# A change to a kernel

A Trainium2 kernel in raw Bass. Each change is traced through the code before it is run; then its result is given, and at the end why.

## The inputs

From the reference program:

~~~python
kernel_name = 'mk_seq_postln_d2_jaxref_r4_2f2ebc'
~~~

The reference program's inputs, by name, type and shape:

~~~text
L0_attn_x: float32 [8, 512, 256]
L0_attn_past_kv: float32 [16, 16, 16]
L0_attn_W_qkv: float32 [256, 768]
L0_attn_gn_weight: float32 [16]
L0_attn_gn_bias: float32 [16]
L0_ffn_W_fc: float32 [1024, 256]
L0_ffn_ln_w: float32 [1024]
L0_ffn_ln_b: float32 [1024]
L0_ffn_W_proj: float32 [256, 1024]
L1_attn_Wq: float32 [256, 256]
L1_attn_Wk: float32 [256, 256]
L1_attn_Wv: float32 [256, 256]
L1_attn_lambda_params: float32 [4]
L1_attn_g1: float32 [256]
L1_attn_g2: float32 [16]
L1_attn_g3: float32 [256]
L1_attn_W1: float32 [256, 256]
L1_attn_W2: float32 [256, 256]
L1_ffn_w_router: float32 [256, 8]
L1_ffn_wi: float32 [8, 256, 1024]
L1_ffn_wo: float32 [8, 1024, 256]
~~~

## The kernel

This version passes the check below. Parts that the changes do not touch are left out, as marked.

~~~python
from contextlib import ExitStack
import numpy as np
import concourse.bass as bass
from concourse import mybir
F32 = mybir.dt.float32
F32R = mybir.dt.float32r
BF16 = mybir.dt.bfloat16
I32 = mybir.dt.int32
U32 = mybir.dt.uint32
ALU = mybir.AluOpType
ACT = mybir.ActivationFunctionType
AX = mybir.AxisListType
P = 128
BATCH, SEQ, DIM = 8, 512, 256
TOKENS = BATCH * SEQ
TILES = TOKENS // P
TPB = SEQ // P
KD = DIM // P
HEADS, HD = 16, 16
HPK = P // HD
HID = 1024
NH = HID // P
# ... lines 23 to 33 left out
EXPERTS, CAP, TOPK, MGROUPS = 8, 160, 2, 2
TPG = TILES // MGROUPS
ROWS = MGROUPS * CAP
SLOTS = EXPERTS * ROWS
# ... lines 38 to 57 left out
    parts["first"] = np.tile(EXPERTS - np.arange(EXPERTS), (P, 1))
    parts["base"] = np.tile(np.arange(EXPERTS) * ROWS, (P, 1))
# ... lines 60 to 68 left out
LAYER0_CONSTS = ("block", "decay", "qdecay", "kdecay", "tiledecay", "even", "odd")
CONSTS, WHERE = constant_table(LAYER0_CONSTS, False)
CONSTS0, WHERE0 = constant_table(LAYER0_CONSTS, True)
class Signal:
    def __init__(self, net, ctx, name, head=0):
        self.sem = ctx.enter_context(net.nc.semaphore(name))
        self.head = head
        net.signals.append(self.sem)
        if head:
            net.nc.sync.sem_inc(self.sem, head)
    def after(self, count):
        return count + self.head
class Steps:
    def __init__(self, sem):
        self.sem, self.base, self.k = sem, 0, 0
    def done(self, more=0):
        self.k += more
        return self.base + self.k
    def enter(self, i, per):
        self.entry, self.per = self.base + self.k, per
        self.base, self.k = self.entry + i * per, 0
    def leave(self, times):
        assert self.k == self.per, (self.k, self.per)
        self.base, self.k = self.entry + times * self.per, 0
class Net:
    def __init__(self, nc, ctx, args):
        self.nc, self.args, self.ctx = nc, args, ctx
        self.sb = lambda name, shape, dt=F32: ctx.enter_context(nc.sbuf_tensor(name, shape, dt))
# ... lines 97 to 99 left out
        self.x_res = self.sb("x_res", [P, TILES, DIM])
# ... lines 101 to 103 left out
        self.xe_dram = nc.dram_tensor("xe_dram", [SLOTS, DIM], F32).ap()
        self.ye_dram = nc.dram_tensor("ye_dram", [SLOTS + 1, DIM], F32).ap()
        self.att_res = self.sb("att_res", [P, TILES, DIM])
        self.lg = self.sb("lg", [P, TILES, EXPERTS])
        self.gates = self.sb("gates", [P, TOPK, TILES])
        self.idx_back = self.sb("idx_back", [P, TILES, TOPK], U32)
        self.const = self.sb("const", [P, CONSTS.shape[1]])
        self.table = {}
# ... lines 112 to 114 left out
        self.wqkvT = self.projections.enter_context(nc.sbuf_tensor("wqkvT", [P, KD, 3 * DIM], F32))
# ... lines 116 to 124 left out
        self.signals = []
# ... lines 126 to 128 left out
def retention(net, ctx):
    nc, a = net.nc, net.args
    def sb(name, shape, dt=F32):
        return ctx.enter_context(nc.sbuf_tensor("r_" + name, shape, dt))
    def ps(name, shape):
        return ctx.enter_context(nc.psum_tensor("r_" + name, shape, F32))
    def sig(name, head=0):
        return Signal(net, ctx, "r_" + name, head)
    w, pkv_raw, w_in = net.w, net.pkv_raw, net.w0_in
# ... lines 138 to 141 left out
    two = range(2)
# ... lines 143 to 192 left out
    cleared = sig("cleared")
# ... lines 194 to 205 left out
    block = ctx.enter_context(nc.Block())
    @block.sync
    def _(sp):
        with sp.Fori(0, BATCH) as b:
            for t in range(TPB):
                sp.wait_ge(x_turned.sem, x_turned.after(b * TPB + (t + 1 - 4)))
                sp.wait_ge(x_kept.sem, x_kept.after(b * TPB + (t + 1 - 4)))
                sp.dma_start(xin[t][:, :], x_rows[bass.ds(b * TPB + t, 1), :, :].rearrange("a p d -> (a p) d"))\
                    .then_inc(x_in[t].sem, 16)
# ... lines 215 to 233 left out
        steps = Steps(pool_step.sem)
# ... lines 235 to 453 left out
        steps = Steps(dve_step.sem)
# ... lines 455 to 500 left out
        scale, shift, tmp = (gaff[:, j, :] for j in range(3))
# ... lines 502 to 521 left out
        def flat(i):
            return net.x_res[:, bass.ds(i, 1), :].rearrange("p a d -> p (a d)")
# ... lines 524 to 569 left out
def rstd_of(pool, steps, out, var, eps, net, scale=1.0):
# ... lines 571 to 574 left out
def staggered(eng, count, front, back, steps=None, per=0):
# ... lines 576 to 587 left out
def batches(eng, body, steps=None, per=0):
    body(0, 0, False, True)
    with eng.Fori(0, BATCH // 2 - 1) as i:
        if steps:
            steps.enter(i, 2 * per)
        for p in range(2):
            body(2 * i + 1 + p, 1 - p, True, True)
        if steps:
            steps.leave(BATCH // 2 - 1)
    body(BATCH - 1, 1, True, False)
def tile_of(net, i):
    return net.x_res[:, bass.ds(i, 1), :].rearrange("p a d -> p (a d)")
class Phase:
    def __init__(self, net, ctx, prefix):
        self.net, self.ctx, self.prefix = net, ctx, prefix
    def sb(self, name, shape, dt=F32):
        return self.ctx.enter_context(self.net.nc.sbuf_tensor(f"{self.prefix}_{name}", shape, dt))
    def ps(self, name, shape):
        return self.ctx.enter_context(self.net.nc.psum_tensor(f"{self.prefix}_{name}", shape, F32))
    def sig(self, name, head=0):
        return Signal(self.net, self.ctx, f"{self.prefix}_{name}", head)
def prepare(net, ctx):
    nc, a = net.nc, net.args
    ph = Phase(net, ctx, "w")
# ... lines 612 to 625 left out
    sums, total, quant, turned, taken, step = (ph.sig(n) for n in ("sums", "total", "quant", "turned", "taken", "step"))
    banks = []
    for n in range(5):
        dst = net.wqkvT[:, :, n * DIM:(n + 1) * DIM] if n < 3 else (net.w1T, net.w2T)[n - 3][:, :, :]
# ... lines 630 to 644 left out
    block = ctx.enter_context(nc.Block())
# ... lines 646 to 658 left out
        for dst, src in ((net.gnw, "L0_attn_gn_weight"), (net.gnb, "L0_attn_gn_bias")):
# ... lines 660 to 665 left out
    def _(act):
        for n in range(SQUARES):
            dst = banks[n][1]
            act.wait_ge(turned.sem, turned.after(n + 1))
            nc.scalar.activation(dst, shaped(bank_of(n), dst), ACT.Copy).then_inc(taken_act.sem, 1)
    @block.vector
    def _(dve):
        steps = Steps(step.sem)
# ... lines 674 to 703 left out
            ins = dve.tensor_scalar(b_cols[:, c, :], net.table["ones"], lnb[:, c:c + 1], None, ALU.mult)
# ... lines 705 to 716 left out
        pe.matmul(pM[:, :], net.table["ones"], absum[:, :], start=True, stop=True).then_inc(total.sem, 1)
        for n, (blocks, _) in enumerate(banks):
# ... lines 719 to 736 left out
def ternary_ffn(net, ctx):
    nc = net.nc
    ph = Phase(net, ctx, "f")
    two, four = range(2), range(4)
# ... lines 741 to 745 left out
    acc = [ph.sb(f"acc{i}", [P, SEQ]) for i in two]
# ... lines 747 to 751 left out
    pY = ph.ps("pY", [P, TPB, 512])
# ... lines 753 to 756 left out
    y_taken, var_ready, rs_ready, xb_ready = ph.sig("y_taken", TPB), ph.sig("var_ready"), ph.sig("rs_ready"), ph.sig("xb_ready")
    rows_ready, yrs_ready, step, pool_step = ph.sig("rows_ready", 1), ph.sig("yrs_ready"), ph.sig("step"), ph.sig("pool_step")
    nc.all_engine_barrier()
    block = ctx.enter_context(nc.Block())
    @block.gpsimd
    def _(pool):
        steps = Steps(pool_step.sem)
        def base(b):
            pool.wait_ge(rows_ready.sem, rows_ready.after(b))
            pool.sem_inc(net.passed_pool, 1)
            pool.tensor_tensor(xb[:, :, :], net.x_res[:, bass.ds(b * TPB, TPB), :],
                               net.u0[:, :].rearrange("p (a d) -> p a d", a=1).broadcast_to([P, TPB, DIM]), ALU.add)\
                .then_inc(xb_ready.sem, 1)
# ... lines 770 to 775 left out
        def add(b, p, c):
# ... lines 777 to 783 left out
        def body(b, p, before, behind):
            if before:
                base(b - 1)
            for c in range(1, NH):
                if c == 7 and before:
                    outer(b - 1)
                add(b, p, c)
                if c == 1 and before:
                    inner(b - 1)
# ... lines 793 to 797 left out
    def _(act):
# ... lines 799 to 815 left out
        def body(b, p, before, behind):
            for c in range(NH):
                gelu(b, c)
                if c or before:
                    square(b if c else b - 1, (c - 1) % NH)
                if behind:
                    if c == 0:
                        act.sem_inc(net.passed_act, 1)
                        copy(b + 1)
                    if c in (4, 6):
                        take(b + 1, 1 - p, (c - 4) // 2)
# ... lines 827 to 832 left out
    def _(pe):
# ... lines 834 to 868 left out
        def body(b, p, before, behind):
            for c in range(NH):
                up(b, p, c)
                if c >= 2:
                    down(b, c - 2)
                elif before:
                    down(b - 1, c + NH - 2)
                    if c == 1:
                        sums(b - 1, 1 - p)
                if behind and c in (3, 5):
                    turn(b + 1, 1 - p, (c - 3) // 2)
# ... lines 880 to 886 left out
    def _(dve):
        steps = Steps(step.sem)
# ... lines 889 to 912 left out
        def rows(b, t):
            if t == 0:
                dve.wait_ge(rs_ready.sem, rs_ready.after(b + 1))
                dve.wait_ge(xb_ready.sem, xb_ready.after(b + 1))
            dve.scalar_tensor_tensor(out=y[:, t, :], in0=y[:, t, :], scalar=rs[:, t:t + 1], in1=xb[:, t, :],
                                     op0=ALU.mult, op1=ALU.add).then_inc(steps.sem, 1)
            dve.wait_ge(steps.sem, steps.done(1))
            dve.bn_stats(yst[:, t, :], y[:, t, :]).then_inc(steps.sem, 1)
            dve.wait_ge(steps.sem, steps.done(1))
            dve.sem_inc(net.passed, 1)
            ins = dve.bn_aggr(ymv[:, t, :], yst[:, t, :])
            if t == TPB - 1:
                ins.then_inc(rows_ready.sem, 1)
# ... lines 926 to 931 left out
        def body(b, p, before, behind):
            for c in range(NH):
                divide(b, c)
                if before:
                    if c == 1:
                        take(b - 1)
                    if 3 <= c < 7:
                        rows(b - 1, c - 3)
                    if c == 7:
                        norm(b - 1)
                if behind and c in (4, 6):
                    low(b + 1, 1 - p, (c - 4) // 2)
# ... lines 944 to 950 left out
def attention_inputs(net, ctx):
    nc, a = net.nc, net.args
    ph = Phase(net, ctx, "q")
    two = range(2)
# ... lines 955 to 974 left out
    step, pool_step = ph.sig("step"), ph.sig("pool_step")
# ... lines 976 to 979 left out
    block = ctx.enter_context(nc.Block())
# ... lines 981 to 997 left out
    def _(pool):
        steps = Steps(pool_step.sem)
        def front(b, p):
            pool.wait_ge(ssq_ready.sem, ssq_ready.after(b + 1))
            rstd_of(pool, steps, rs[p][:, :], ssq[p][:, :], RMS_EPS, net, 1.0 / DIM).then_inc(rs_ready.sem, 1)
        def body(b, p, before, behind):
            if behind:
                front(b + 1, 1 - p)
            for n in range(ITEMS):
                m = ITEMS * b + n
                pool.wait_ge(full_ready.sem, full_ready.after(m + 1))
                pool.wait_ge(third_ready.sem, third_ready.after(m + 1 - 3))
                pool.tensor_tensor(rest[n % 3][:, :, :, :], full[n % 3][:, :, :, :], part(p, n, 0), ALU.subtract).then_inc(rest_ready.sem, 1)
        front(0, 0)
        batches(pool, body, steps, 1)
    @block.scalar
    def _(act):
# ... lines 1015 to 1035 left out
        def body(b, p, before, behind):
# ... lines 1037 to 1054 left out
    def _(pe):
# ... lines 1056 to 1063 left out
        def body(b, p, before, behind):
            first = isinstance(b, int) and b == 0
# ... lines 1066 to 1083 left out
    def _(dve):
        steps = Steps(step.sem)
# ... lines 1086 to 1108 left out
        def body(b, p, before, behind):
            dve.wait_ge(stored[p].sem, stored[p].after(48 * (b // 2) if isinstance(b, int) else 24 * (b - p)))
            for n in range(ITEMS):
                m = ITEMS * b + n
                dst = full[n % 3][:, :, :, :].rearrange("p t g w -> p (t g w)")
# ... lines 1114 to 1141 left out
def per_token_attention(net, ctx):
    nc, a = net.nc, net.args
    ph = Phase(net, ctx, "t")
    two = range(2)
# ... lines 1146 to 1163 left out
        ph.sig(n, 4) for n in ("a_made", "o_made", "first_ready", "rest_ready", "second_ready", "third_ready"))
    o_taken, w_made, w_act, w_dve = (ph.sig(n, 4) for n in ("o_taken", "w_made", "w_act", "w_dve"))
    squared, sums_ready, root_ready, scaled, es_ready, er_ready = (
        ph.sig(n) for n in ("squared", "sums_ready", "root_ready", "scaled", "es_ready", "er_ready"))
    step = ph.sig("step")
# ... lines 1169 to 1172 left out
    block = ctx.enter_context(nc.Block())
    @block.sync
    def _(sp):
# ... lines 1176 to 1180 left out
        def rows(dst, src, u, s, diagonal, sig):
            for j in range(GROUPS):
                to = dst[j * HD:(j + 1) * HD, j * HD:(j + 1) * HD, :, :] if diagonal else dst[j * HD:(j + 1) * HD, :, :, :]
                sp.dma_start(to.rearrange("p h s w -> p h (s w)"),
                             src[:, :, bass.ds(u * GROUPS + j, 1), s, :, :].rearrange("e h t s w -> e (h t) (s w)")).then_inc(sig.sem, 16)
# ... lines 1186 to 1199 left out
    def _(pool):
        pool.memset(zeroed(kb, 1), 0.0).then_inc(cleared_k.sem, 1)
        pool.memset(zeroed(vb, 1), 0.0).then_inc(cleared_v.sem, 1)
        def split(u, c):
            n = CH * u + c
            pool.wait_ge(first_ready.sem, first_ready.after(n + 1))
            pool.wait_ge(third_ready.sem, third_ready.after(n + 1 - 2))
            pool.tensor_tensor(rest[c % 2][:, :, :], rest[c % 2][:, :, :], at[c % 2][:, 0, :, :], ALU.subtract).then_inc(rest_ready.sem, 1)
            pool.wait_ge(second_ready.sem, second_ready.after(n + 1))
            pool.tensor_tensor(at[c % 2][:, 2, :, :], rest[c % 2][:, :, :], at[c % 2][:, 1, :, :], ALU.subtract).then_inc(third_ready.sem, 1)
        with pool.Fori(0, UNITS) as u:
            for c in range(CH):
                split(u, c)
# ... lines 1213 to 1263 left out
    def _(act):
# ... lines 1265 to 1289 left out
        def row_roots(u):
# ... lines 1291 to 1296 left out
            nc.scalar.activation(er[:, :], es[:, :], ACT.Sqrt, bias=net.table["rmseps"], scale=1.0 / DIM).then_inc(er_ready.sem, 1)
# ... lines 1298 to 1317 left out
    def _(dve):
        steps = Steps(step.sem)
# ... lines 1320 to 1325 left out
        def inverse(root, mean_sq_scale, sums, out):
            dve.reciprocal(out, root).then_inc(steps.sem, 1)
            dve.wait_ge(steps.sem, steps.done(1))
            dve.tensor_scalar(root, sums, mean_sq_scale, RMS_EPS, ALU.mult, ALU.add).then_inc(steps.sem, 1)
# ... lines 1330 to 1334 left out
            dve.tensor_scalar(root, root, -0.5, 1.5, ALU.mult, ALU.add).then_inc(steps.sem, 1)
# ... lines 1336 to 1343 left out
        def head_sums(u):
            dve.wait_ge(squared.sem, squared.after(u + 1))
            dve.tensor_reduce(hs[:, :], sqall[:, :].rearrange("p (g d) -> p g d", d=HD), AX.X, ALU.add).then_inc(sums_ready.sem, 1)
# ... lines 1347 to 1355 left out
        def row_norm(u):
            dve.wait_ge(er_ready.sem, er_ready.after(u + 1))
            inverse(er[:, :], 1.0 / DIM, es[:, :], ey[:, :])
            for j in range(GROUPS):
                dve.tensor_scalar(mrow[:, j, :], g3[:, :], ey[:, j:j + 1], 1.0, ALU.mult, ALU.add).then_inc(steps.sem, 1)
# ... lines 1361 to 1376 left out
        with dve.Fori(1, UNITS) as u:
            steps.enter(u - 1, 6 + 1 + 6 + GROUPS + 1)
            unit(u, True)
            steps.leave(UNITS - 1)
        heads(UNITS - 1)
# ... lines 1382 to 1429 stand in the diff
        def turn(b):
            pe.wait_ge(copied.sem, copied.after(b + 1))
            if not isinstance(b, int) or b:
                pe.wait_ge(aT_ready.sem, aT_ready.after(b))
            for k in range(KD):
                for t in range(TPB):
                    mm = pe.transpose(pX[:, k, t * P:(t + 1) * P], ac[:, t, k * P:(k + 1) * P], net.table["ident"])
# ... lines 1437 to 1445 left out
        def down(b):
            pe.wait_ge(gelued.sem, gelued.after(2 * b + 2))
            for h in two:
                pe.wait_ge(y_taken.sem, y_taken.after(2 * b + h + 1 - 2))
# ... lines 1450 to 1454 left out
        def turn_x(b, k):
            if k == 0:
                pe.wait_ge(xn_ready.sem, xn_ready.after(b + 1))
            pe.wait_ge(xT_ready.sem, xT_ready.after(2 * b + k))
            for t in range(TPB):
                mm = pe.transpose(pZ[:, t * P:(t + 1) * P], xn[:, t, k * P:(k + 1) * P], net.table["ident"])
            mm.then_inc(z_turned.sem, 1)
# ... lines 1462 to 1472 stand in the diff
                turn(b + 1)
            down(b)
            if before:
                turn_x(b - 1, 1)
            if behind:
# ... lines 1478 to 1489 stand in the diff
            act.sem_inc(net.passed_act, 1)
            for t in range(TPB):
                att = net.att_res[:, bass.ds(b * TPB + t, 1), :].rearrange("p a d -> p (a d)")
                ins = nc.scalar.activation(ac[:, t, :], att, ACT.Copy)
# ... lines 1494 to 1497 left out
        def gelu(b):
            for m in two:
                act.wait_ge(h_made.sem, h_made.after(2 * b + m + 1))
                if m == 0 and (not isinstance(b, int) or b):
                    act.wait_ge(y_made.sem, y_made.after(2 * b))
                nc.scalar.activation(hT[:, m, :], pH[m][:, :], ACT.Gelu).then_inc(gelued.sem, 1)
        def take_x(b, k):
# ... lines 1505 to 1511 stand in the diff
                take_x(b - 1, 0)
            if behind:
                take(b + 1)
            if before:
# ... lines 1516 to 1535 stand in the diff
                ins = dve.bn_stats(yst[:, t, :], y[:, t, :])
            ins.then_inc(steps.sem, 1)
            dve.wait_ge(steps.sem, steps.done(1))
            dve.sem_inc(net.passed, 1)
# ... lines 1540 to 1542 left out
        def norm(b):
            dve.wait_ge(yrs_ready.sem, yrs_ready.after(b + 1))
            dve.wait_ge(z_turned.sem, z_turned.after(2 * b))
            for t in range(TPB):
                ins = dve.tensor_scalar(xn[:, t, :], y[:, t, :], ymv[:, t, 0:1], yrs[:, t:t + 1], ALU.subtract, ALU.mult)
            ins.then_inc(xn_ready.sem, 1)
            for t in range(TPB):
                ins = dve.tensor_scalar(tile_of(net, b * TPB + t), y[:, t, :], ymv[:, t, 0:1], yrs[:, t:t + 1], ALU.subtract, ALU.mult)
            ins.then_inc(steps.sem, 1)
            dve.wait_ge(steps.sem, steps.done(1))
# ... lines 1553 to 1702 stand in the diff
    sp.dma_start(net.wo[p][:, :, :], a["L1_ffn_wo"][bass.ds(e, 1), :, :].rearrange("a (k p) n -> p (a k) n", p=P)).then_inc(net.w_in[p].sem, 16)
def experts(net, ctx):
    nc = net.nc
    ph = Phase(net, ctx, "e")
    two = range(2)
    wi, wo, w_in = net.wi, net.wo, net.w_in
    wih, wil = (ph.sb(n, [P, KD, HID], F32R) for n in ("wih", "wil"))
# ... lines 1710 to 1719 left out
        ph.sig(n, 3) for n in ("turned", "x_split", "h_made", "h_high", "h_split", "d_made", "d_act", "d_dve"))
    wi_high, wi_split, wo_high, wo_split, step = (ph.sig(n) for n in ("wi_high", "wi_split", "wo_high", "wo_split", "step"))
    DTILES = [(0, 0, 128), (128, 0, 128), (ROWS - P, P - RTILES[2][1], P)]
    def later(i, n):
        return not isinstance(i, int) or i >= n
    def in_pairs(eng, body, steps=None, per=0):
# ... lines 1726 to 1734 left out
    nc.all_engine_barrier()
    block = ctx.enter_context(nc.Block())
    @block.sync
    def _(sp):
        def front(e, p):
            if later(e, 2):
                sp.wait_ge(d_made.sem, d_made.after(3 * (e - 1)))
            for r, (r0, n) in enumerate(RTILES):
                sp.dma_start(xr[p][0:n, r, :], net.xe_dram[bass.ds(e * ROWS + r0, n), :]).then_inc(x_in[p].sem, 16)
            if later(e, 2):
                load_expert(net, sp, e, p)
        def back(e, p):
            for r, (r0, n) in enumerate(RTILES):
# ... lines 1748 to 1753 left out
                first = DTILES[r][1]
                sp.dma_start(net.ye_dram[bass.ds(e * ROWS + r0, n), :], yo[p][first:first + n, r, :]).then_inc(stored[p].sem, 16)
# ... lines 1756 to 1763 left out
        for p in two:
            sp.wait_ge(stored[p].sem, stored[p].after(48 * EXPERTS // 2))
    @block.tensor
    def _(pe):
# ... lines 1768 to 1775 left out
        def body(e, p, behind):
# ... lines 1777 to 1804 left out
    def _(act):
# ... lines 1806 to 1814 left out
        def body(e, p, behind):
# ... lines 1816 to 1823 left out
            for r in (0, 2):
                first, last = DTILES[r][1:]
# ... lines 1826 to 1833 left out
    def _(dve):
# ... lines 1835 to 1849 left out
        def body(e, p, behind):
# ... lines 1851 to 1866 left out
def combine(net, ctx):
    nc = net.nc
    ph = Phase(net, ctx, "c")
    NB = 8
    NG = 4
# ... lines 1872 to 1877 left out
    ya_used, ymv_ready, yrs_ready, normed, step, pool_step, ones_ready = (
        ph.sig(n, h) for n, h in (("ya_used", NB), ("ymv_ready", 0), ("yrs_ready", 0), ("normed", NB), ("step", 0),
                                  ("pool_step", 0), ("ones_ready", 0)))
    out_rows = net.out.rearrange("b (t p) d -> (b t) p d", p=P)
    nc.all_engine_barrier()
    block = ctx.enter_context(nc.Block())
    @block.gpsimd
    def _(pool):
        steps = Steps(pool_step.sem)
        def gather(b, g):
            n = b * NB + g * NG
            pool.wait_ge(ya_used.sem, ya_used.after(n + NG - NB))
            pool.tensor_copy(idx[g][:, :, :], net.idx_back[:, bass.ds(n, NG), :]).then_inc(steps.sem, 1)
            pool.wait_ge(steps.sem, steps.done(1))
            pool.sem_inc(net.passed_pool, 1)
            for t in range(NG):
                for k in range(TOPK):
                    pool.indirect_dma_start(ya[g * NG + t][k][:, :], None, net.ye_dram[:, :],
                                            bass.IndirectOffsetOnAxis(ap=idx[g][:, t, k:k + 1], axis=0),
                                            bounds_check=SLOTS, oob_is_err=False).then_inc(gathered[g * NG + t].sem, 16)
# ... lines 1898 to 1912 left out
    def _(dve):
        steps = Steps(step.sem)
        def add_rows(b, g):
            for t in range(g * NG, (g + 1) * NG):
# ... lines 1917 to 1919 left out
                src = tile_of(net, i)
                for k in range(TOPK):
                    gate = net.gates[:, k, bass.ds(i, 1)]
# ... lines 1923 to 1925 left out
                    src = y[t][:, :]
                dve.sem_inc(ya_used.sem, 1)
                dve.bn_stats(yst[g][:, t % NG, :], y[t][:, :]).then_inc(steps.sem, 1)
                dve.wait_ge(steps.sem, steps.done(1))
                dve.sem_inc(net.passed, 1)
# ... lines 1931 to 1948 left out
        norm_rows(2 * (TILES // NB) - 1, 1)
    @block.sync
    def _(sp):
        with sp.Fori(0, TILES // NB) as b:
            for t in range(NB):
                i = b * NB + t
                sp.wait_ge(normed.sem, normed.after(i + 1))
# ... lines 1956 to 1962 stand in the diff
        net = Net(nc, whole, args)
        net.out = out
        for phase in PHASES[:phases]:
            net.signals = []
            with ExitStack() as ctx:
                phase(net, ctx)
            if phase is ternary_ffn:
# ... lines 1970 to 1972 left out
            for sem in net.signals:
# ... lines 1974 to 1976 left out
        if shown:
            with ExitStack() as ctx:
                done = ctx.enter_context(nc.semaphore("shown"))
                block = ctx.enter_context(nc.Block())
                src = net.att_res if shown == "att" else net.x_res
                @block.sync
                def _(sp):
                    sp.dma_start(out.rearrange("b (t p) d -> p (b t) d", p=P), src[:, :, :]).then_inc(done, 16)
                    sp.wait_ge(done, 16)
# ... lines 1986 to 1989 left out
def kernel(**inputs):
# ... lines 1991 to 1995 left out
    args = {n: nc.dram_tensor(n, a.shape, mybir.dt.from_np(a.dtype), kind="ExternalInput").ap() for n, a in arrays.items()}
# ... lines 1997 to 1999 left out
~~~

## The check

Each version is built for the chip and then run in the instruction-level simulator with its race detector on. The run must end, and the outputs must be finite and agree with the reference within bounds. A version can fail by a data race, a semaphore race, a deadlock, NaN or inf, wrong values, a read of memory that it has not written, or a refusal by the build. The simulator fills memory that was never written with NaN and refuses most reads of bytes that still belong to an earlier tile.

## Change 1, to the kernel above

~~~diff
--- before.py
+++ after.py
@@ -1382,48 +1382,98 @@
         head_sums(UNITS - 1)
         head_norm(UNITS - 1)
         row_norm(UNITS - 1)
-def attention_mlp(net, ctx):
+def attention_mlp_and_route(net, ctx):
     nc, a = net.nc, net.args
     ph = Phase(net, ctx, "m")
+    net.wi = [net.sb(f"wi{i}", [P, KD, HID]) for i in range(2)]
+    net.wo = [net.sb(f"wo{i}", [P, NH, DIM]) for i in range(2)]
+    own, net.signals = net.signals, []
+    net.w_in = [Signal(net, net.ctx, f"w_in{i}") for i in range(2)]
+    net.signals = own
     two = range(2)
     wr = ph.sb("wr", [P, KD, EXPERTS])
     ac = ph.sb("ac", [P, TPB, DIM])
     aT = ph.sb("aT", [P, KD, SEQ])
     hT = ph.sb("hT", [P, KD, SEQ])
-    s = [ph.sb(f"s{i}", [P, TPB, DIM]) for i in two]
+    s = ph.sb("s", [P, TPB, DIM])
     y, xn = ph.sb("y", [P, TPB, DIM]), ph.sb("xn", [P, TPB, DIM])
     xT = ph.sb("xT", [P, KD, SEQ])
     yst, ymv, yrs = ph.sb("yst", [P, TPB, 6]), ph.sb("ymv", [P, TPB, 2]), ph.sb("yrs", [P, TPB])
     pX = ph.ps("pX", [P, KD, SEQ])
     pH = [ph.ps(f"pH{i}", [P, SEQ]) for i in two]
     pY = [ph.ps(f"pY{i}", [P, 2, DIM]) for i in two]
-    pZ, pL = ph.ps("pZ", [P, SEQ]), ph.ps("pL", [P, TPB, EXPERTS])
+    pZ, pLC = ph.ps("pZ", [P, SEQ]), ph.ps("pLC", [P, 512])
+    pL = pLC[:, 0:TPB * EXPERTS].rearrange("p (t e) -> p t e", e=EXPERTS)
+    pC = pLC[:, TPB * EXPERTS:TPB * EXPERTS + TOPK * TPG * EXPERTS]
     w_in, copied, turned, aT_ready = (ph.sig(n) for n in ("w_in", "copied", "turned", "aT_ready"))
     h_made, gelued, y_made, y_taken = ph.sig("h_made"), ph.sig("gelued"), ph.sig("y_made", 2), ph.sig("y_taken", 2)
     s_ready, mv_ready, yrs_ready, xn_ready = (ph.sig(n) for n in ("s_ready", "mv_ready", "yrs_ready", "xn_ready"))
     z_turned, xT_ready, l_made, l_taken = ph.sig("z_turned", 2), ph.sig("xT_ready", 1), ph.sig("l_made", 1), ph.sig("l_taken", 1)
     step, pool_step = ph.sig("step"), ph.sig("pool_step")
+    lg = net.lg
+    pr, s8, tmp = ph.sb("pr", [P, TILES, EXPERTS]), ph.sb("s8", [P, TILES, EXPERTS]), ph.sb("tmp", [P, TILES, EXPERTS])
+    m1 = ph.sb("m1", [P, TILES])
+    big = [P, MGROUPS, TOPK, TPG, EXPERTS]
+    mask, pos, tot = ph.sb("mask", big), ph.sb("pos", big), ph.sb("tot", big)
+    acc = [ph.sb(f"acc{i}", big) for i in two]
+    posk, row, keep, idxf = (ph.sb(n, big[:-1]) for n in ("posk", "row", "keep", "idxf"))
+    idx_out = ph.sb("idx_out", big[:-1], U32)
+    zeros = ph.sb("zeros", [P, SLOTS // P * DIM])
+    shifted, exped, mask_ready, n_made, n_taken, p_made, p_taken, idx_ready, cleared = (
+        ph.sig(n) for n in ("shifted", "exped", "mask_ready", "n_made", "n_taken", "p_made", "p_taken", "idx_ready", "cleared"))
+    zero_ready, sent = ph.sig("zero_ready"), ph.sig("sent")
+    GB = BATCH // MGROUPS
+    def all_batches(eng, body, steps=None, per=0):
+        body(0, False, True)
+        with eng.Fori(1, GB) as b:
+            if steps:
+                steps.enter(b - 1, per)
+            body(b, True, True)
+            if steps:
+                steps.leave(GB - 1)
+        for b in range(GB, BATCH):
+            body(b, True, b < BATCH - 1)
     nc.all_engine_barrier()
     block = ctx.enter_context(nc.Block())
     @block.sync
     def _(sp):
         sp.dma_start(wr[:, :, :], a["L1_ffn_w_router"].rearrange("(k p) n -> p k n", p=P)).then_inc(w_in.sem, 16)
         sp.wait_ge(w_in.sem, w_in.after(16))
+        sp.wait_ge(zero_ready.sem, zero_ready.after(1))
+        sp.dma_start(net.xe_dram.rearrange("(p r) d -> p (r d)", p=P), zeros[:, :]).then_inc(cleared.sem, 16)
+        sp.dma_start(net.ye_dram[SLOTS:SLOTS + 1, :], zeros[0:1, 0:DIM]).then_inc(cleared.sem, 16)
+        for e in range(2):
+            load_expert(net, sp, e, e)
+        sp.wait_ge(cleared.sem, cleared.after(32))
     @block.gpsimd
     def _(pool):
         steps = Steps(pool_step.sem)
-        def base(b, p):
-            pool.wait_ge(y_taken.sem, y_taken.after(2 * b - 2))
+        def base(b):
+            pool.wait_ge(y_taken.sem, y_taken.after(2 * b))
             pool.sem_inc(net.passed_pool, 1)
-            pool.tensor_tensor(s[p][:, :, :], net.x_res[:, bass.ds(b * TPB, TPB), :], net.att_res[:, bass.ds(b * TPB, TPB), :], ALU.add)\
+            pool.tensor_tensor(s[:, :, :], net.x_res[:, bass.ds(b * TPB, TPB), :], net.att_res[:, bass.ds(b * TPB, TPB), :], ALU.add)\
                 .then_inc(s_ready.sem, 1)
-        def body(b, p, before, behind):
-            if behind:
-                base(b + 1, 1 - p)
+        def send(g, first, last):
+            pool.wait_ge(idx_ready.sem, idx_ready.after(g + 1))
+            pool.wait_ge(cleared.sem, cleared.after(32))
+            for n in range(first, last):
+                k, t = n // TPG, n % TPG
+                pool.indirect_dma_start(net.xe_dram[:, :], bass.IndirectOffsetOnAxis(ap=idx_out[:, g, k, t:t + 1], axis=0),
+                                        net.x_res[:, g * TPG + t, :], None, bounds_check=SLOTS - 1, oob_is_err=False)\
+                    .then_inc(sent.sem, 16)
+        EARLY = 10
+        def body(b, before, behind):
             pool.wait_ge(mv_ready.sem, mv_ready.after(b + 1))
             rstd_of(pool, steps, yrs[:, :], ymv[:, :, 1], LN_EPS, net).then_inc(yrs_ready.sem, 1)
-        base(0, 0)
-        batches(pool, body, steps, 1)
+            if behind:
+                base(b + 1)
+            if isinstance(b, int) and b == BATCH - 2:
+                send(0, 0, EARLY)
+        base(0)
+        all_batches(pool, body, steps, 1)
+        send(0, EARLY, TOPK * TPG)
+        send(1, 0, TOPK * TPG)
+        pool.wait_ge(sent.sem, sent.after(16 * MGROUPS * TOPK * TPG))
     @block.tensor
     def _(pe):
         pe.wait_ge(w_in.sem, w_in.after(16))
@@ -1462,11 +1512,20 @@
         def logits(b):
             pe.wait_ge(xT_ready.sem, xT_ready.after(2 * b + 2))
             pe.wait_ge(l_taken.sem, l_taken.after(b))
+            if isinstance(b, int) and b > GB:
+                pe.wait_ge(p_taken.sem, p_taken.after(1))
             for t in range(TPB):
                 for k in range(KD):
                     mm = pe.matmul(pL[:, t, :], xT[:, k, t * P:(t + 1) * P], wr[:, k, :], start=(k == 0), stop=(k == KD - 1))
             mm.then_inc(l_made.sem, 1)
-        def body(b, p, before, behind):
+        def count(g, kept):
+            pe.wait_ge(mask_ready.sem, mask_ready.after(g + 1))
+            pe.wait_ge(l_taken.sem, l_taken.after(kept))
+            chosen = mask[:, g, :, :, :].rearrange("p k t e -> p (k t e)")
+            pe.matmul(pC, net.table["ones"], chosen, start=True, stop=True).then_inc(n_made.sem, 1)
+            pe.wait_ge(n_taken.sem, n_taken.after(g + 1))
+            pe.matmul(pC, net.table["tri"], chosen, start=True, stop=True).then_inc(p_made.sem, 1)
+        def body(b, before, behind):
             if before:
                 turn_x(b - 1, 0)
             if behind:
@@ -1478,12 +1537,15 @@
                 up(b + 1)
             if before:
                 logits(b - 1)
+            if isinstance(b, int) and b == GB + 1:
+                count(0, GB + 1)
         turn(0)
         up(0)
-        batches(pe, body)
+        all_batches(pe, body)
         turn_x(BATCH - 1, 0)
         turn_x(BATCH - 1, 1)
         logits(BATCH - 1)
+        count(1, BATCH)
     @block.scalar
     def _(act):
         def copy(b):
@@ -1505,7 +1567,11 @@
             act.wait_ge(z_turned.sem, z_turned.after(2 * b + k + 1))
             act.wait_ge(l_made.sem, l_made.after(b))
             nc.scalar.activation(xT[:, k, :], pZ[:, :], ACT.Copy).then_inc(xT_ready.sem, 1)
-        def body(b, p, before, behind):
+        def exp(g):
+            tiles = slice(g * TPG, (g + 1) * TPG)
+            act.wait_ge(shifted.sem, shifted.after(g + 1))
+            nc.scalar.activation(pr[:, tiles, :], lg[:, tiles, :], ACT.Exp).then_inc(exped.sem, 1)
+        def body(b, before, behind):
             if behind:
                 copy(b + 1)
             if before:
@@ -1516,20 +1582,23 @@
                 take_x(b - 1, 1)
             if behind:
                 gelu(b + 1)
+            if isinstance(b, int) and b == GB:
+                exp(0)
         copy(0)
         take(0)
         gelu(0)
-        batches(act, body)
+        all_batches(act, body)
         take_x(BATCH - 1, 0)
         take_x(BATCH - 1, 1)
+        exp(1)
     @block.vector
     def _(dve):
         steps = Steps(step.sem)
-        def rows(b, p):
+        def rows(b):
             dve.wait_ge(s_ready.sem, s_ready.after(b + 1))
             for h in two:
                 dve.wait_ge(y_made.sem, y_made.after(2 * b + h + 1))
-                dve.tensor_tensor(y[:, 2 * h:2 * h + 2, :], pY[h][:, :, :], s[p][:, 2 * h:2 * h + 2, :], ALU.add).then_inc(y_taken.sem, 1)
+                dve.tensor_tensor(y[:, 2 * h:2 * h + 2, :], pY[h][:, :, :], s[:, 2 * h:2 * h + 2, :], ALU.add).then_inc(y_taken.sem, 1)
             for t in range(TPB):
                 if t % 2 == 0:
                     dve.wait_ge(y_taken.sem, y_taken.after(2 * b + t // 2 + 1))
@@ -1553,150 +1622,99 @@
         def keep_logits(b):
             dve.wait_ge(l_made.sem, l_made.after(b + 1))
             dve.tensor_copy(net.lg[:, bass.ds(b * TPB, TPB), :], pL[:, :, :]).then_inc(l_taken.sem, 1)
-        def body(b, p, before, behind):
-            rows(b, p)
+        def choose(g):
+            tiles = slice(g * TPG, (g + 1) * TPG)
+            lgg, prg, s8g, tmpg, m1g = lg[:, tiles, :], pr[:, tiles, :], s8[:, tiles, :], tmp[:, tiles, :], m1[:, tiles]
+            def each(x):
+                return x.rearrange("p (t a) -> p t a", a=1).broadcast_to([P, TPG, EXPERTS])
+            dve.tensor_reduce(m1g, lgg, AX.X, ALU.max).then_inc(steps.sem, 1)
+            dve.wait_ge(steps.sem, steps.done(1))
+            dve.tensor_tensor(lgg, lgg, each(m1g), ALU.subtract).then_inc(shifted.sem, 1)
+            dve.wait_ge(exped.sem, exped.after(g + 1))
+            dve.tensor_reduce(m1g, prg, AX.X, ALU.add).then_inc(steps.sem, 1)
+            dve.wait_ge(steps.sem, steps.done(1))
+            dve.reciprocal(m1g, m1g).then_inc(steps.sem, 1)
+            dve.wait_ge(steps.sem, steps.done(1))
+            dve.tensor_tensor(prg, prg, each(m1g), ALU.mult).then_inc(steps.sem, 1)
+            dve.wait_ge(steps.sem, steps.done(1))
+            first = net.table["first"].rearrange("p (a e) -> p a e", a=1).broadcast_to([P, TPG, EXPERTS])
+            for k in range(TOPK):
+                gate, chosen = net.gates[:, k, tiles], mask[:, g, k, :, :]
+                dve.tensor_reduce(gate, prg, AX.X, ALU.max).then_inc(steps.sem, 1)
+                dve.wait_ge(steps.sem, steps.done(1))
+                dve.tensor_tensor(s8g, prg, each(gate), ALU.is_equal).then_inc(steps.sem, 1)
+                dve.wait_ge(steps.sem, steps.done(1))
+                dve.tensor_tensor(s8g, s8g, first, ALU.mult).then_inc(steps.sem, 1)
+                dve.wait_ge(steps.sem, steps.done(1))
+                dve.tensor_reduce(m1g, s8g, AX.X, ALU.max).then_inc(steps.sem, 1)
+                dve.wait_ge(steps.sem, steps.done(1))
+                dve.tensor_tensor(chosen, s8g, each(m1g), ALU.is_equal).then_inc(steps.sem, 1)
+                dve.wait_ge(steps.sem, steps.done(1))
+                if k < TOPK - 1:
+                    dve.scalar_tensor_tensor(out=prg, in0=chosen, scalar=-2.0, in1=prg, op0=ALU.mult, op1=ALU.add).then_inc(steps.sem, 1)
+                    dve.wait_ge(steps.sem, steps.done(1))
+            dve.sem_inc(mask_ready.sem, 1)
+        def place(g):
+            maskg, posg, totg = mask[:, g, :, :, :], pos[:, g, :, :, :], tot[:, g, :, :, :]
+            def flat(t):
+                return t.rearrange("p k t e -> p (k t e)")
+            def five(t):
+                return t.rearrange("p k t e -> p (k t) e")
+            def four(t):
+                return t[:, g, :, :].rearrange("p k t -> p (k t)")
+            dve.wait_ge(n_made.sem, n_made.after(g + 1))
+            dve.tensor_copy(flat(totg), pC).then_inc(n_taken.sem, 1)
+            dve.wait_ge(n_taken.sem, n_taken.after(g + 1))
+            av = [five(totg)] + [five(t[:, g, :, :, :]) for t in acc]
+            src, dst, dist = 0, 1, 1
+            while dist < TOPK * TPG:
+                dve.tensor_copy(av[dst][:, 0:dist, :], av[src][:, 0:dist, :])
+                dve.tensor_tensor(av[dst][:, dist:, :], av[src][:, dist:, :], av[src][:, 0:TOPK * TPG - dist, :], ALU.add).then_inc(steps.sem, 1)
+                dve.wait_ge(steps.sem, steps.done(1))
+                src, dst, dist = dst, 3 - dst, 2 * dist
+            upto = acc[src - 1][:, g, :, :, :]
+            dve.tensor_tensor(flat(upto), flat(upto), flat(totg), ALU.subtract).then_inc(steps.sem, 1)
+            dve.wait_ge(steps.sem, steps.done(1))
+            dve.wait_ge(p_made.sem, p_made.after(g + 1))
+            dve.tensor_tensor(flat(posg), pC, flat(upto), ALU.add).then_inc(p_taken.sem, 1)
+            dve.wait_ge(p_taken.sem, p_taken.after(g + 1))
+            dve.tensor_tensor(flat(posg), flat(posg), flat(maskg), ALU.mult).then_inc(steps.sem, 1)
+            dve.wait_ge(steps.sem, steps.done(1))
+            dve.tensor_reduce(four(posk), five(posg), AX.X, ALU.add).then_inc(steps.sem, 1)
+            dve.wait_ge(steps.sem, steps.done(1))
+            base = net.table["base"].rearrange("p (a e) -> p a e", a=1).broadcast_to([P, TOPK * TPG, EXPERTS])
+            dve.tensor_tensor(five(posg), five(maskg), base, ALU.mult).then_inc(steps.sem, 1)
+            dve.wait_ge(steps.sem, steps.done(1))
+            dve.tensor_reduce(four(row), five(posg), AX.X, ALU.add).then_inc(steps.sem, 1)
+            dve.wait_ge(steps.sem, steps.done(1))
+            dve.scalar_tensor_tensor(out=four(row), in0=four(row), scalar=float(g * CAP - 1), in1=four(posk),
+                                     op0=ALU.add, op1=ALU.add).then_inc(steps.sem, 1)
+            dve.wait_ge(steps.sem, steps.done(1))
+            dve.tensor_scalar(four(keep), four(posk), float(CAP), None, ALU.is_le).then_inc(steps.sem, 1)
+            dve.wait_ge(steps.sem, steps.done(1))
+            dve.tensor_scalar(four(idxf), four(row), float(SLOTS), None, ALU.subtract).then_inc(steps.sem, 1)
+            dve.wait_ge(steps.sem, steps.done(1))
+            dve.tensor_tensor(four(idxf), four(idxf), four(keep), ALU.mult).then_inc(steps.sem, 1)
+            dve.wait_ge(steps.sem, steps.done(1))
+            dve.tensor_scalar(four(idxf), four(idxf), float(SLOTS), None, ALU.add).then_inc(steps.sem, 1)
+            dve.wait_ge(steps.sem, steps.done(1))
+            dve.tensor_copy(four(idx_out), four(idxf))
+            dve.tensor_copy(net.idx_back[:, g * TPG:(g + 1) * TPG, :].rearrange("p t k -> p k t"), idxf[:, g, :, :]).then_inc(idx_ready.sem, 1)
+        def body(b, before, behind):
+            rows(b)
             norm(b)
             if before:
                 keep_logits(b - 1)
-        batches(dve, body, steps, 2)
+            if isinstance(b, int) and b == GB:
+                choose(0)
+            if isinstance(b, int) and b == GB + 1:
+                place(0)
+        dve.memset(zeros[:, :], 0.0).then_inc(zero_ready.sem, 1)
+        all_batches(dve, body, steps, 2)
         keep_logits(BATCH - 1)
-def route(net, ctx):
-    nc, a = net.nc, net.args
-    ph = Phase(net, ctx, "g")
-    net.wi = [net.sb(f"wi{i}", [P, KD, HID]) for i in range(2)]
-    net.wo = [net.sb(f"wo{i}", [P, NH, DIM]) for i in range(2)]
-    own, net.signals = net.signals, []
-    net.w_in = [Signal(net, net.ctx, f"w_in{i}") for i in range(2)]
-    net.signals = own
-    two = range(2)
-    lg = net.lg
-    pr, s8, tmp = ph.sb("pr", [P, TILES, EXPERTS]), ph.sb("s8", [P, TILES, EXPERTS]), ph.sb("tmp", [P, TILES, EXPERTS])
-    m1 = ph.sb("m1", [P, TILES])
-    big = [P, MGROUPS, TOPK, TPG, EXPERTS]
-    mask, pos, tot = ph.sb("mask", big), ph.sb("pos", big), ph.sb("tot", big)
-    acc = [ph.sb(f"acc{i}", big) for i in two]
-    posk, row, keep, idxf = (ph.sb(n, big[:-1]) for n in ("posk", "row", "keep", "idxf"))
-    idx_out = ph.sb("idx_out", big[:-1], U32)
-    zeros = ph.sb("zeros", [P, SLOTS // P * DIM])
-    pP, pN = ph.ps("pP", [P, 512]), ph.ps("pN", [P, 512])
-    shifted, exped, mask_ready, counted, idx_ready, step, cleared = (
-        ph.sig(n) for n in ("shifted", "exped", "mask_ready", "counted", "idx_ready", "step", "cleared"))
-    zero_ready, sent = ph.sig("zero_ready"), ph.sig("sent")
-    def flat(t):
-        return t[:, :, :, :, :].rearrange("p g k t e -> p (g k t e)")
-    nc.all_engine_barrier()
-    block = ctx.enter_context(nc.Block())
-    @block.sync
-    def _(sp):
-        for e in range(2):
-            load_expert(net, sp, e, e)
-        sp.wait_ge(zero_ready.sem, zero_ready.after(1))
-        sp.dma_start(net.xe_dram.rearrange("(p r) d -> p (r d)", p=P), zeros[:, :]).then_inc(cleared.sem, 16)
-        sp.dma_start(net.ye_dram[SLOTS:SLOTS + 1, :], zeros[0:1, 0:DIM]).then_inc(cleared.sem, 16)
-        sp.wait_ge(cleared.sem, cleared.after(32))
-    @block.gpsimd
-    def _(pool):
-        pool.wait_ge(idx_ready.sem, idx_ready.after(1))
-        pool.wait_ge(cleared.sem, cleared.after(32))
-        for g in range(MGROUPS):
-            for k in range(TOPK):
-                for t in range(TPG):
-                    pool.indirect_dma_start(net.xe_dram[:, :], bass.IndirectOffsetOnAxis(ap=idx_out[:, g, k, t:t + 1], axis=0),
-                                            net.x_res[:, g * TPG + t, :], None, bounds_check=SLOTS - 1, oob_is_err=False)\
-                        .then_inc(sent.sem, 16)
-        pool.wait_ge(sent.sem, sent.after(16 * MGROUPS * TOPK * TPG))
-    @block.tensor
-    def _(pe):
-        pe.wait_ge(mask_ready.sem, mask_ready.after(1))
-        pe.matmul(pP[:, :], net.table["tri"], flat(mask), start=True, stop=True)
-        pe.matmul(pN[:, :], net.table["ones"], flat(mask), start=True, stop=True).then_inc(counted.sem, 1)
-    @block.scalar
-    def _(act):
-        act.wait_ge(shifted.sem, shifted.after(1))
-        nc.scalar.activation(pr[:, :, :], lg[:, :, :], ACT.Exp).then_inc(exped.sem, 1)
-    @block.vector
-    def _(dve):
-        dve.memset(zeros[:, :], 0.0).then_inc(zero_ready.sem, 1)
-        steps = Steps(step.sem)
-        def each(x):
-            return x[:, :].rearrange("p (t a) -> p t a", a=1).broadcast_to([P, TILES, EXPERTS])
-        dve.tensor_reduce(m1[:, :], lg[:, :, :], AX.X, ALU.max).then_inc(steps.sem, 1)
-        dve.wait_ge(steps.sem, steps.done(1))
-        dve.tensor_tensor(lg[:, :, :], lg[:, :, :], each(m1), ALU.subtract).then_inc(shifted.sem, 1)
-        dve.wait_ge(exped.sem, exped.after(1))
-        dve.tensor_reduce(m1[:, :], pr[:, :, :], AX.X, ALU.add).then_inc(steps.sem, 1)
-        dve.wait_ge(steps.sem, steps.done(1))
-        dve.reciprocal(m1[:, :], m1[:, :]).then_inc(steps.sem, 1)
-        dve.wait_ge(steps.sem, steps.done(1))
-        dve.tensor_tensor(pr[:, :, :], pr[:, :, :], each(m1), ALU.mult).then_inc(steps.sem, 1)
-        dve.wait_ge(steps.sem, steps.done(1))
-        first = net.table["first"].rearrange("p (a e) -> p a e", a=1).broadcast_to([P, TILES, EXPERTS])
-        mview = mask[:, :, :, :, :]
-        for k in range(TOPK):
-            gate = net.gates[:, k, :]
-            dve.tensor_reduce(gate, pr[:, :, :], AX.X, ALU.max).then_inc(steps.sem, 1)
-            dve.wait_ge(steps.sem, steps.done(1))
-            dve.tensor_tensor(s8[:, :, :], pr[:, :, :], gate.rearrange("p (t a) -> p t a", a=1).broadcast_to([P, TILES, EXPERTS]), ALU.is_equal).then_inc(steps.sem, 1)
-            dve.wait_ge(steps.sem, steps.done(1))
-            dve.tensor_tensor(s8[:, :, :], s8[:, :, :], first, ALU.mult).then_inc(steps.sem, 1)
-            dve.wait_ge(steps.sem, steps.done(1))
-            dve.tensor_reduce(m1[:, :], s8[:, :, :], AX.X, ALU.max).then_inc(steps.sem, 1)
-            dve.wait_ge(steps.sem, steps.done(1))
-            dve.tensor_tensor(tmp[:, :, :], s8[:, :, :], each(m1), ALU.is_equal).then_inc(steps.sem, 1)
-            dve.wait_ge(steps.sem, steps.done(1))
-            dve.tensor_copy(mview[:, :, k, :, :], tmp[:, :, :].rearrange("p (g t) e -> p g t e", g=MGROUPS)).then_inc(steps.sem, 1)
-            dve.wait_ge(steps.sem, steps.done(1))
-            dve.scalar_tensor_tensor(out=pr[:, :, :], in0=tmp[:, :, :], scalar=-2.0, in1=pr[:, :, :], op0=ALU.mult, op1=ALU.add).then_inc(steps.sem, 1)
-            dve.wait_ge(steps.sem, steps.done(1))
-        dve.sem_inc(mask_ready.sem, 1)
-        dve.wait_ge(counted.sem, counted.after(1))
-        dve.tensor_copy(flat(tot), pN[:, :]).then_inc(steps.sem, 1)
-        dve.wait_ge(steps.sem, steps.done(1))
-        dve.tensor_copy(flat(acc[0]), flat(tot)).then_inc(steps.sem, 1)
-        dve.wait_ge(steps.sem, steps.done(1))
-        src, dist = 0, 1
-        av = [t[:, :, :, :, :].rearrange("p g k t e -> p g (k t) e") for t in acc]
-        while dist < TOPK * TPG:
-            dve.tensor_copy(av[1 - src][:, :, 0:dist, :], av[src][:, :, 0:dist, :]).then_inc(steps.sem, 1)
-            dve.wait_ge(steps.sem, steps.done(1))
-            dve.tensor_tensor(av[1 - src][:, :, dist:, :], av[src][:, :, dist:, :], av[src][:, :, 0:TOPK * TPG - dist, :], ALU.add).then_inc(steps.sem, 1)
-            dve.wait_ge(steps.sem, steps.done(1))
-            src, dist = 1 - src, 2 * dist
-        dve.tensor_tensor(flat(acc[src]), flat(acc[src]), flat(tot), ALU.subtract).then_inc(steps.sem, 1)
-        dve.wait_ge(steps.sem, steps.done(1))
-        dve.tensor_tensor(flat(pos), pP[:, :], flat(acc[src]), ALU.add).then_inc(steps.sem, 1)
-        dve.wait_ge(steps.sem, steps.done(1))
-        dve.tensor_tensor(flat(pos), flat(pos), flat(mask), ALU.mult).then_inc(steps.sem, 1)
-        dve.wait_ge(steps.sem, steps.done(1))
-        def f4(t):
-            return t[:, :, :, :].rearrange("p g k t -> p (g k t)")
-        def f5(t):
-            return t[:, :, :, :, :].rearrange("p g k t e -> p (g k t) e")
-        dve.tensor_reduce(f4(posk), f5(pos), AX.X, ALU.add).then_inc(steps.sem, 1)
-        dve.wait_ge(steps.sem, steps.done(1))
-        base = net.table["base"].rearrange("p (a e) -> p a e", a=1).broadcast_to([P, MGROUPS * TOPK * TPG, EXPERTS])
-        dve.tensor_tensor(f5(pos), f5(mask), base, ALU.mult).then_inc(steps.sem, 1)
-        dve.wait_ge(steps.sem, steps.done(1))
-        dve.tensor_reduce(f4(row), f5(pos), AX.X, ALU.add).then_inc(steps.sem, 1)
-        dve.wait_ge(steps.sem, steps.done(1))
-        for g in range(MGROUPS):
-            r = row[:, g, :, :].rearrange("p k t -> p (k t)")
-            dve.scalar_tensor_tensor(out=r, in0=r, scalar=float(g * CAP - 1), in1=posk[:, g, :, :].rearrange("p k t -> p (k t)"),
-                               op0=ALU.add, op1=ALU.add).then_inc(steps.sem, 1)
-            dve.wait_ge(steps.sem, steps.done(1))
-        dve.tensor_scalar(f4(keep), f4(posk), float(CAP), None, ALU.is_le).then_inc(steps.sem, 1)
-        dve.wait_ge(steps.sem, steps.done(1))
-        dve.tensor_scalar(f4(idxf), f4(row), float(SLOTS), None, ALU.subtract).then_inc(steps.sem, 1)
-        dve.wait_ge(steps.sem, steps.done(1))
-        dve.tensor_tensor(f4(idxf), f4(idxf), f4(keep), ALU.mult).then_inc(steps.sem, 1)
-        dve.wait_ge(steps.sem, steps.done(1))
-        dve.tensor_scalar(f4(idxf), f4(idxf), float(SLOTS), None, ALU.add).then_inc(steps.sem, 1)
-        dve.wait_ge(steps.sem, steps.done(1))
-        dve.tensor_copy(idx_out[:, :, :, :].rearrange("p g k t -> p (g k t)"), f4(idxf)).then_inc(steps.sem, 1)
-        dve.wait_ge(steps.sem, steps.done(1))
-        dve.tensor_copy(net.idx_back[:, :, :].rearrange("p (g t) k -> p g k t", g=MGROUPS), idxf[:, :, :, :]).then_inc(steps.sem, 1)
-        dve.wait_ge(steps.sem, steps.done(1))
-        dve.sem_inc(idx_ready.sem, 1)
+        dve.wait_ge(l_taken.sem, l_taken.after(BATCH))
+        choose(1)
+        place(1)
 def load_expert(net, sp, e, p):
     a = net.args
     sp.dma_start(net.wi[p][:, :, :], a["L1_ffn_wi"][bass.ds(e, 1), :, :].rearrange("a (k p) n -> p (a k) n", p=P)).then_inc(net.w_in[p].sem, 16)
@@ -1956,7 +1974,7 @@
                 sp.dma_start(out_rows[bass.ds(i, 1), :, :].rearrange("a p d -> (a p) d"), yo[t][:, :]).then_inc(stored[t].sem, 16)
         for s in stored:
             sp.wait_ge(s.sem, s.after(16 * TILES // NB))
-PHASES = [prepare, retention, ternary_ffn, attention_inputs, per_token_attention, attention_mlp, route, experts, combine]
+PHASES = [prepare, retention, ternary_ffn, attention_inputs, per_token_attention, attention_mlp_and_route, experts, combine]
 FINAL = True
 def program(nc, args, out, phases=len(PHASES), shown=False):
     with ExitStack() as whole:
~~~

### Trace

1. Hunks in order.
- Head of `attention_mlp_and_route`: `net.wi`, `net.wo` and `net.w_in` are created one phase earlier. `s` falls from two buffers to one. PSUM `pL` becomes a slice of `pLC`, with `pC` beside it. The router's SBUF tiles and new signals join this phase, and `all_batches` replaces `batches`.
- SP: zero-fill of `xe_dram` and of the last row of `ye_dram`, and two `load_expert` calls.
- Pool: `base` moves after `rstd_of`; `send` scatters per group.
- PE: an extra wait in `logits`, and a new `count`.
- ACT: `exp(g)`.
- DVE: `choose(g)` and `place(g)` act on half the tiles, called inside batches 4 and 5 and after the loop.
- `PHASES`: two entries become one.

2. PSUM. `pX` is 2 x 512 fp32, two banks; `pH` two; each `pY` is 2 x 256 fp32, so two in all; `pZ` one; `pLC` one. The sum is 8, which the Trainium skill's PSUM page gives as the number of banks. `pL` holds columns 0 to 31 of `pLC`. `TPG` is 16, so `pC` is 2 x 16 x 8 = 256 columns, 32 to 287. It fits.

3. SBUF. Visible large items per partition: `x_res` and `att_res` 32 KiB each, `wi` and `wo` 32 KiB together, `zeros` 20 x 256 x 4 = 20 KiB, seven 4 KiB batch tiles, five 2 KiB `big` tiles. That is about 154 KiB. The constants, `w1T`, `w2T` and some other tiles have left-out sizes, so no exact total can be formed; nothing printed reaches the limit.

4. Loop counts. `GB` is 4. `all_batches` emits b=0, a loop over b=1..3, then 4..7 as Python ints. `rows` and `norm` take 2 DVE steps in total, matching `per=2`; `enter(b - 1, per)` has base entry + 0, 2, 4, and `leave(3)` gives entry + 6. The choose and place steps fall only at int b, outside the loop. These agree.

5. Can the single `s` be overwritten early? `base(b)` waits `y_taken.after(2 * b)`, meaning 2b real increments. Each increment is attached to the `tensor_tensor` that reads half of `s`. For `base(1)` that is two increments, both halves of batch 0. Pool does `base(b + 1)` only after `mv_ready` for b, which needs `rows(b)` and not `rows(b+1)`. No cycle; closed by that wait.

6. Does `pC` collide with `pL` in one bank? `count(0, 5)` stands in PE body 5 after `logits(4)` and waits `l_taken.after(5)`, so the copy of logits 4 is complete. The ones matmul precedes `n_made`; DVE copies and raises `n_taken`; PE waits it before the `tri` matmul. `logits(5)`, in body 6, has b=5 > 4 and waits `p_taken.after(1)`, which the DVE read of `pC` raises. `count(1, 8)` waits eight logits copies. Each `start=True` clears bits of the whole bank, as the PSUM page says, but no accumulation group is open across it. Closed by the `p_taken` wait.

7. Deadlock around `choose(0)`? DVE body 4 does `rows(4)`, `norm(4)`, `keep_logits(3)`, then waits `exped`. ACT body 4 reaches `exp(0)` after `take_x(3, 1)` and `gelu(5)`. Those need PE's `turn_x(3, 1)` and `up(5)`, both in PE body 4 before `logits(3)`, and none needs a DVE step after `choose(0)`. In body 5, PE `count(0)` needs the mask from DVE body 4. In Pool body 6, `send(0, 0, 10)` needs `idx_ready` from DVE body 5. No cycle.

8. What does `choose(0)` read first? Its first line is `dve.tensor_reduce(m1g, lgg, AX.X, ALU.max)` with tiles 0 to 15 of `lg`. Batch 3 occupies tiles 12 to 15. Those are written by `dve.tensor_copy(net.lg[:, bass.ds(b * TPB, TPB), :], pL[:, :, :]).then_inc(l_taken.sem, 1)` in `keep_logits(3)`. In body 4 the lines are `keep_logits(b - 1)` and then `choose(0)`. Is there a wait between?
`keep_logits` ends at its copy. `choose` makes only views and a nested function before the reduce. No `wait_ge` on `l_taken` is issued by DVE there. PE waits on `l_taken`, but that does not hold DVE. The earlier step waits in `norm(4)` were issued before the copy and cannot cover it.

9. Does queue order cover it? The Trainium skill's VectorE page says the pipeline drain does not make a same-engine read-after-write safe, and gives as measured that a reader of the tail just written sees stale columns without a semaphore. Here the reader takes exactly the tail of group 0 immediately after its writer. By contrast the second call has `dve.wait_ge(l_taken.sem, l_taken.after(BATCH))` before `choose(1)`. So the copy of batch 3 into `lg` and the reduce over `lg` have no completion order: an unordered write and read of SBUF tiles 12 to 15. The subsequent subtract comes after a wait on the reduce's own increment, so it is not the first unordered pair.

10. Remaining `choose`: each producer increments `steps` and is waited; the mask is written straight by the `is_equal`, and `mask_ready` follows its wait. `prg` is reduced only for k=0's exclusion; the dropped last exclusion is not read afterwards.

11. `place`: the scan starts at (src, dst) = (0, 1) with dist 1, 2, 4, 8, 16. Destinations are 1, 2, 1, 2, 1, so src ends at 1 and `acc[0]` is right. Each unsignalled copy and the add beside it write disjoint parts, and the following wait is on the later add. `n_taken` is waited before `totg` is read. The result minus `totg` is the exclusive prefix. The index arithmetic repeats the removed formula per group.

12. Scatter: `idx_out` is copied first and `idx_back` carries `idx_ready`; the two do not read each other's output. ScalarE/VectorE queues are given as strict FIFO, and the increment sits on the later copy. `send` also waits `cleared.after(32)`, both zeroing DMAs in full. `x_res` tiles 0 to 15 are written by norms 0 to 3, with a step wait in `norm`. The last wait on `sent` is 16 x 64 = 1024, equal to 10 + 22 + 32 scatters.

13. Weighing: bank sharing, the single `s`, the scan and the waits between engines close. The gap in step 8 stands on every schedule, since no instruction orders the pair. In-order simulation could still give finite, right numbers, but the race detector should name the pair first. Forecast: a data race on `lg` between `keep_logits(3)` and `choose(0)`.

Verdict before the run: it fails with a data race (chance of passing: 8 in 100).

### Result

The version failed with a data race.

~~~text
RaceCondition: Single-core race (core 0)
READ(lg) without proper synchronization with prior op WRITE(lg) which is DVE instruction #1216, but this READ is only synchronized with DVE instructions through #1215.
Prior Instruction I-10019 : DVE TensorCopy wait:S[m_l_made]>=5 out=[dt.float32@lg_set+96:[[256, 128], [1, 32]]] in=[dt.float32@m_pLC_set:[[512, 128], [1, 32]]]  update:S[m_l_taken]++1
Current Instruction I-10020 : DVE TensorReduce out=[dt.float32@m_m1_set:[[32, 128], [1, 16]]] in=[dt.float32@lg_set:[[256, 128], [8, 16], [1, 8]]] op=AluOpType.max axis=AxisListType.X  update:S[m_step]++1
~~~

## Trying a fix

Step 8 of the trace found this fault. The prior instruction is the `TensorCopy` of `keep_logits(3)`, writing 32 elements at `lg_set+96`, tiles 12 to 15, as DVE #1216. The current `TensorReduce` of `choose(0)` reads 16 tiles, ordered only through #1215. It needs a wait on the fourth real `l_taken` increment.

~~~diff
--- before.py
+++ after.py
@@ -1707,4 +1707,5 @@
                 keep_logits(b - 1)
             if isinstance(b, int) and b == GB:
+                dve.wait_ge(l_taken.sem, l_taken.after(GB))
                 choose(0)
             if isinstance(b, int) and b == GB + 1:
~~~

`keep_logits` for batches 0 to 3 gives `GB` = 4 real increments, and `after` adds the head, so the wait is for 5. All four are issued earlier on DVE, so it cannot deadlock, and it uses no `steps` count. `choose(1)` already has its wait. The remaining risk is a fault that the first one hid, in `place`, the scatter, or left-out code. The waits recounted there close, so a pass is likely. Chance of passing: 88 in 100.

The patched version passed the check.

The pass bears out the missing wait as the fault, and no second fault was named; the patched version was not run on a chip. The added `dve.wait_ge(l_taken.sem, l_taken.after(GB))` cures it. It asks for exactly the four copies that `choose(0)` reads, so it gives up only the unsafe overlap of reduce and copy. `choose(1)` already had its wait, so no other printed place needs mending.

## Why change 1 failed

The ground comes from the Trainium skill's VectorE page: the pipeline drain does not make a same-engine read after write safe. For the race detector such a pair on the vector engine needs a wait that covers the writer's completion, or an explicit drain or an all-engine barrier between the two. Before the change, the reduce stood in `route`, and that phase's `nc.all_engine_barrier()` stood between the last copy into `lg` and the reduce.

Chip harm is not settled. The page gives stale data as measured when the reader takes the tail of the tile just written. Here 96 elements per partition are read before the freshly written 32, so the wait is required but the staleness is unproven.

The trace in hindsight. The forecast was right, and steps 8 and 9 reached the very pair that the message prints.

Step 9 is false in "the reader takes exactly the tail of group 0": the reduce reads all 128 elements from offset 0, and the copy's 32 are the last quarter. The missing order stands, but the measured tail case is not matched exactly. Step 10 is false in "each producer increments `steps`": the subtract increments `shifted`, and DVE is ordered behind it through ACT, which waits on `shifted` and raises `exped`.

The recounts of 8 banks, 154 KiB, step offsets 0, 2, 4 and 6, the scan ending at `acc[0]`, and 1024 for `sent` agree. Step 7 leans in part on left-out lines such as those of `up`. The pass of the patched version settles the doubts on `pC`, the single `s`, the scan and deadlock for the simulator only.

To carry over. When a consumer moves from behind a phase barrier to directly after its producer on the vector queue, check that the consumer's own engine waits on the producer's completion increment, or on an increment that is itself ordered after it. A wait on that semaphore by another engine does not by itself order the pair.
